# Decoder block: attention, context mixing and a routed expert feed-forward

A Trainium2 kernel in raw Bass, and a series of changes to it. Each change is traced through the code, then its result is given.

The kernel runs one instruction stream per engine and orders them by named semaphores. The first part walks over the `B` token blocks of 128 rows as a software pipeline: in step `i` the engines work on blocks `i` to `i - 4` at different stages, with matmul results in PSUM buffers such as `t0`, `tp`, `vp` and `qk_ps`. VectorE then builds routing tables, and the second part walks over slots of 128 gathered rows: in step `k` slot `k` is transposed, slot `k - 1` goes through the gate and up matmuls, and slot `k - 2` through the down matmul and an accumulating scatter. Expert weights arrive in `wraw` from the sync queue, and ScalarE and VectorE split them into high and low parts in the two-sided buffer `wexp` while the other side is in use. Counts on `wlo_ok`, `whi_ok`, `m_xg`, `m_xT`, `m_idg` and the like tell each engine when a buffer is full or free.

## The inputs

The reference program's inputs, by name, type and shape:

~~~text
x: float32 [16, 128, 512]
ctx_2048: float32 [16, 128, 512]
L0_attn_w_qkv: float32 [512, 1536]
L0_attn_w_proj: float32 [512, 512]
L0_xattn_w: float32 [512]
L0_xattn_u: float32 [512]
L0_ffn_Wg: float32 [8, 512]
L0_ffn_W1: float32 [8, 352, 512]
L0_ffn_W2: float32 [8, 352, 512]
L0_ffn_W3: float32 [8, 512, 352]
~~~

## The kernel

This version passes the check below. Parts that the changes do not touch are left out, as marked.

~~~python
from contextlib import ExitStack
import concourse.bass as bass
from concourse import mybir
F32 = mybir.dt.float32
F32R = mybir.dt.float32r
U32 = mybir.dt.uint32
I32 = mybir.dt.int32
ALU = mybir.AluOpType
ACT = mybir.ActivationFunctionType
AX_X = mybir.AxisListType.X
P = 128
D = 512
KD = D // P
H = 16
HD = D // H
HB = P // HD
NEG = -1e38
EPS = 1e-5
E = 8
FH = 352
KF = 3
W12 = KD * 2 * FH
WE = W12 + KF * D
NS = 40
WQ = WE // 4
SCALE = float(HD) ** -0.5
CONSTS = [("ident", P), ("cos", HD), ("sin", HD), ("iota", P), ("tri", P), ("ones", P), ("mask", P),
          ("thr", 15), ("tok", 32), ("spare", 1)]
def wait_prev(eng, sem, n):
    if isinstance(n, int) and n <= 0:
        return
    eng.wait_ge(sem, n)
def decoder(nc, x, ctxT, w_qkv, w_proj, wkv_wu, wgT, w_moe, consts, x3_dram, out):
    B = x.shape[0] // P
    with ExitStack() as ctx:
        def sb(name, shape, dt=F32):
            return ctx.enter_context(nc.sbuf_tensor(name, shape, dt))
        def ps(name, shape):
            return ctx.enter_context(nc.psum_tensor(name, shape, F32))
        def sem(name):
            return ctx.enter_context(nc.semaphore(name))
# ... lines 42 to 117 left out
        x3T = relu[:, 2]
        hsb = qT[:].rearrange("p k n -> p (k n)")[:, 0:KF * P]
        gsb = kT[:, 0:FH]
        ea = kk
        names = """const_in w_tab_in wg_in stats1 mean1 lnv1 rstd1_ok xn_ok xnT_ps xhi xlo q_ps k_ps v_ps
        rope_a rope_b rope_c qk_ok ropeq_read ropek_read v_ok qT_ps kT_ps qT_ok kb_ok zero_ok s_ps
        mx_ok nb_ok exp_ok pt_ps pt_ok pv_ps rinv_ok o_ok oT_ps ohi olo proj_ps x1_ok st2 mv2_ok
        ln2 rs2 kn_ok knT_ps kT_ok vT_in ev_ok tab_ok om_ok kk_ok dm_ok rla rlb ea_ok ez_ok p_ok q_ok ap_ok
        nd_ok lnd rd_ok y_ok yT_ps x2_ok st3 mv3_ok ln3 rs3 x3_ok x3_out ones_ok wsplit_act wsplit_dve
        out_done wlo_ok whi_ok x2_out spare_out x3T_ps x3T_ok sc_ps sc_ok top_ok oh_ok
        ds_ok e12_ok rk_ps sl_ok sel_ok inv_ps tab_set step m_idg m_xg m_xT m_xhi m_xlo m_gu m_silu m_h m_hT
        m_hhi m_hlo m_y m_yok m_sc held held_x held_y""".split()
        s = {n: sem(n) for n in names}
        x_in = [sem(f"x_in{g}") for g in range(4)]
        wq_in = [sem(f"wq_in{k}") for k in range(KD)]
        wp_in = sem("wp_in")
        wraw_in = [sem("wraw_in0"), sem("wraw_in1")]
        groups = [(0, 1), (1, 4), (4, 10), (10, B)]
        block = ctx.enter_context(nc.Block())
        def schedule(eng, body):
            for i in range(5):
                body(i, True, i >= 1, i >= 2, i >= 3, i >= 4)
            with eng.Fori(5, B) as i:
                body(i, True, True, True, True, True)
            for i in range(B, B + 4):
                body(i, False, i < B + 1, i < B + 2, i < B + 3, True)
        def slots(eng, body):
            n = eng.value_load(nslot[0:1, 0:1], min_val=E - 3, max_val=NS - 4) + 3
            for k in range(3):
                body(k, True, k >= 1, k >= 2)
            with eng.Fori(3, n) as k:
                body(k, True, True, True)
            body(n, False, True, True)
            body(n + 1, False, False, True)
        def split_next(eng, k, rest):
            code = eng.value_load(tab[0:1, 1, bass.ds(k - 2, 1)], min_val=8, max_val=8 * E + 7)
            for half in range(2):
                with eng.If((code >> half) & 1 == 1):
                    other = (code >> 2) & 1
                    nxt = code >> 3
                    if not rest and half == 0:
                        wait_prev(eng, s["m_y"], k - 2)
                    if not rest:
                        eng.wait_ge(wraw_in[half], 16 * nxt + 16)
                    for q in (2 * half, 2 * half + 1):
                        a = q * WQ
                        hi = wexp[:, bass.ds(other, 1), 0, a:a + WQ].rearrange("p o n -> p (o n)")
                        lo = wexp[:, bass.ds(other, 1), 1, a:a + WQ].rearrange("p o n -> p (o n)")
                        if rest:
                            eng.wait_ge(s["whi_ok"], 4 * nxt + q + 1)
                            nc.vector.tensor_tensor(lo, wraw[:, a:a + WQ], hi.bitcast(F32), ALU.subtract).then_inc(s["wlo_ok"], 1)
                        else:
                            nc.scalar.activation(hi, wraw[:, a:a + WQ], ACT.Copy).then_inc(s["whi_ok"], 1)
        sel_p = wexp[:, 1].rearrange("p s n -> p (s n)")[:, 0:2 * B * P].rearrange("p (a n) -> p a n", n=P)
        sel_v = wexp[:, 1].rearrange("p s n -> p (s n)")[:, 2 * B * P:2 * B * (P + 3 * NS)].rearrange(
            "p (a v n) -> p a v n", v=3, n=NS)
        pos = [0]
        def tmp(*shape):
            n = 1
            for d in shape:
                n *= d
            a = scratch[:, pos[0]:pos[0] + n]
            pos[0] += n
            if len(shape) == 1:
                return a
            names = "abcd"[:len(shape)]
            return a.rearrange(f"p ({' '.join(names)}) -> p {' '.join(names)}", **dict(zip(names, shape)))
# ... lines 185 to 191 left out
        def _(pool):
            def rotate(i, A, Bs, U, C, Ds):
                e = i - 4
                if Ds:
                    pool.wait_ge(s["rd_ok"], e + 1)
                    wait_prev(pool, s["yT_ps"], e)
                    nc.gpsimd.tensor_tensor(yT[:], apq[:, 0, :], rden[:], ALU.mult).then_inc(s["y_ok"], 1)
                if A:
                    for w, read in enumerate(("ropeq_read", "ropek_read")):
                        pool.wait_ge(s["rope_a"], 2 * i + w + 1)
                        pool.wait_ge(s[read], 2 * i + 2)
                        nc.gpsimd.tensor_tensor(qk[:, w, :], qk[:, w, :], rot[:, w, :], ALU.add).then_inc(s["qk_ok"], 1)
            schedule(pool, rotate)
            pool.wait_ge(s["x3_out"], 16 * B)
            pool.wait_ge(s["x2_out"], 16 * B)
            pool.wait_ge(s["spare_out"], 32)
            pool.wait_ge(s["tab_set"], 1)
            nc.gpsimd.memset(holdp[:], 0.0).then_inc(s["held"], 1)
            pool.wait_ge(s["held"], 1)
            def gather():
                nc.gpsimd.indirect_dma_start(xn[:], None, x3_dram, bass.IndirectOffsetOnAxis(ap=idg[:], axis=0)).then_inc(s["m_xg"], 16)
            pool.wait_ge(s["m_idg"], 1)
            gather()
            def carry(c, sem):
                nc.gpsimd.tensor_tensor(holdp[:, c:c + 1], holdp[:, 2:3], holdp[:, 2:3], ALU.add).then_inc(sem, 1)
            def moe(k, X, M1, M2):
                if X:
                    wait_prev(pool, s["held_x"], k)
                    pool.wait_ge(s["m_idg"], k + 2)
                    pool.wait_ge(s["m_xT"], k + 1)
                    carry(0, s["held_x"])
                    gather()
                if M2:
                    wait_prev(pool, s["held_y"], k - 2)
                    pool.wait_ge(s["m_yok"], k - 1)
                    carry(1, s["held_y"])
                    nc.gpsimd.indirect_dma_start(out, bass.IndirectOffsetOnAxis(ap=ids_out[:], axis=0), o_sb[:], None,
                                                 compute_op=ALU.add).then_inc(s["m_sc"], 16)
            slots(pool, moe)
            n = pool.value_load(nslot[0:1, 0:1], min_val=E - 3, max_val=NS - 4) + 3
            pool.wait_ge(s["m_sc"], 16 * n)
            pool.wait_ge(s["m_xg"], 16 * (n + 1))
        @block.sync
        def _(sp):
            sp.dma_start(cst[:], consts).then_inc(s["const_in"], 16)
            xv = x.rearrange("(b t) d -> t b d", t=P)
            sp.dma_start(xres[:, 0:1, :], xv[:, 0:1, :]).then_inc(x_in[0], 16)
            for k in range(KD):
                sp.dma_start(wqkv_raw[:, k, :], w_qkv[k * P:(k + 1) * P, :]).then_inc(wq_in[k], 16)
            sp.dma_start(wproj_raw, w_proj.rearrange("(k p) n -> p k n", p=P)).then_inc(wp_in, 16)
            sp.dma_start(wg_sb[:], wgT).then_inc(s["wg_in"], 16)
            sp.dma_start(wu_in[:], wkv_wu).then_inc(s["w_tab_in"], 16)
            for g, (a, b) in enumerate(groups[1:]):
                sp.dma_start(xres[:, a:b, :], xv[:, a:b, :]).then_inc(x_in[g + 1], 16)
            sp.wait_ge(s["zero_ok"], 1)
            sp.dma_start(x3_dram[B * P:B * P + P, :], o_sb[:]).then_inc(s["spare_out"], 16)
            sp.dma_start(out[B * P:B * P + P, :], o_sb[:]).then_inc(s["spare_out"], 16)
            def body(i, A, Bs, U, C, Ds):
                if C:
                    c = i - 3
                    wait_prev(sp, s["ev_ok"], c)
                    sp.dma_start(vT[:].rearrange("p (k t) -> p k t", k=KD), ctxT[bass.ds(c, 1)].rearrange("o p k t -> p (o k) t")).then_inc(s["vT_in"], 16)
                if Ds:
                    e = i - 4
                    sp.wait_ge(s["x2_ok"], e + 1)
                    sp.dma_start(out[bass.ds(e * P, P), :], xres[:, bass.ds(e, 1), :].rearrange("p o n -> p (o n)")).then_inc(s["x2_out"], 16)
                    sp.wait_ge(s["x3_ok"], e + 1)
                    sp.dma_start(x3_dram[bass.ds(e * P, P), :], x3n[:]).then_inc(s["x3_out"], 16)
            schedule(sp, body)
            sp.wait_ge(s["kT_ps"], B)
            for e in range(E):
                for half in range(2):
                    if e > 0:
                        sp.wait_ge(s["wlo_ok"], 4 * (e - 1) + 2 * half + 2)
                    a = 2 * half * WQ
                    sp.dma_start(wraw[:, a:a + 2 * WQ], w_moe[e][:, a:a + 2 * WQ]).then_inc(wraw_in[half], 16)
            sp.wait_ge(s["x2_out"], 16 * B)
            sp.wait_ge(s["x3_out"], 16 * B)
        @block.tensor
        def _(pe):
            def three(dst, k, hi, lo, w_hi, w_lo, first, last):
                pe.matmul(dst, hi[:, k, :], w_hi, start=first, stop=False)
                pe.matmul(dst, hi[:, k, :], w_lo, start=False, stop=False)
                return pe.matmul(dst, lo[:, k, :], w_hi, start=False, stop=last)
            def turn(dst, src):
                for k in range(KD):
                    mm = pe.transpose(dst[:, k * P:(k + 1) * P], src[:, k * P:(k + 1) * P], idm)
                return mm
            def project(dst, hi, lo, w_hi, w_lo, a):
                for k in range(KD):
                    mm = three(dst, k, hi, lo, w_hi[:, k, a:a + D], w_lo[:, k, a:a + D], k == 0, k == KD - 1)
                return mm
            pe.wait_ge(s["const_in"], 16)
            def body(i, A, Bs, U, C, Ds):
                t, u, c, e = i - 1, i - 2, i - 3, i - 4
                def score(j):
                    pe.matmul(so[:, j % 2, :], qT[:, j, :], kblk[:, j].rearrange("p r n -> p (r n)"),
                              start=True, stop=True).then_inc(s["s_ps"], 1)
                def turn_prob(j):
                    pe.wait_ge(s["exp_ok"], 4 * t + j + 1)
                    for r in range(HB):
                        mm = pe.transpose(tp[:, j % 2, r * P:(r + 1) * P], prob[:, HB * j + r, :], idm)
                    mm.then_inc(s["pt_ps"], 1)
                def pv(j):
                    for r in range(HB):
                        h = HB * j + r
                        a = (h % 8) * (HD + 1)
                        mm = pe.matmul(so[:, h // 8, a:a + HD + 1], probT[:, h, :], vext[:, h, :], start=True, stop=True)
                    mm.then_inc(s["pv_ps"], 1)
                if C:
                    pe.wait_ge(s["kn_ok"], c + 1)
                    if isinstance(i, int) and i <= 4:
                        pe.wait_ge(s["xlo"], i)
                    else:
                        pe.wait_ge(s["sc_ok"], e)
                    turn(t0[:], kn).then_inc(s["knT_ps"], 1)
                if Bs:
                    pe.wait_ge(s["qk_ok"], 2 * t + 2)
                    wait_prev(pe, s["pt_ok"], 4 * t)
                    turn(tp[:, 0, :], qk[:, 0, :]).then_inc(s["qT_ps"], 1)
                    turn(tp[:, 1, :], qk[:, 1, :]).then_inc(s["kT_ps"], 1)
                if Bs:
                    if isinstance(i, int) and i <= 2:
                        wait_prev(pe, s["v_ok"], t)
                    else:
                        pe.wait_ge(s["x1_ok"], i - 2)
                    project(vp[:], xnT_hi, xnT_lo, wqkv_hi, wqkv_lo, 2 * D).then_inc(s["v_ps"], 1)
                if A:
                    pe.wait_ge(s["xn_ok"], i + 1)
                    if C:
                        pe.wait_ge(s["kT_ok"], c + 1)
                    else:
                        wait_prev(pe, s["xlo"], i)
                    turn(t0[:], xn).then_inc(s["xnT_ps"], 1)
                if Bs:
                    pe.wait_ge(s["qT_ok"], t + 1)
                    pe.wait_ge(s["kb_ok"], 4 * t + 4)
                    wait_prev(pe, s["o_ok"], 2 * t)
                    score(0)
                    score(1)
                if U:
                    pe.wait_ge(s["o_ok"], 2 * u + 2)
                    if Bs:
                        pe.wait_ge(s["v_ok"], t + 1)
                    else:
                        pe.wait_ge(s["x1_ok"], u)
                    turn(vp[:], o_sb).then_inc(s["oT_ps"], 1)
                if A:
                    if isinstance(i, int) and i == 0:
                        pe.wait_ge(s["wsplit_dve"], KD)
                        pe.wait_ge(s["wsplit_act"], KD)
                    pe.wait_ge(s["xhi"], i + 1)
                    pe.wait_ge(s["xlo"], i + 1)
                    wait_prev(pe, s["ropeq_read"], 2 * i)
                    project(qk_ps[:, 0, :], xnT_hi, xnT_lo, wqkv_hi, wqkv_lo, 0).then_inc(s["q_ps"], 1)
                if Bs:
                    pe.wait_ge(s["exp_ok"], 4 * t + 1)
                    score(2)
                    turn_prob(0)
                    pe.wait_ge(s["exp_ok"], 4 * t + 2)
                    score(3)
                    turn_prob(1)
                if Ds:
                    pe.wait_ge(s["y_ok"], e + 1)
                    if A:
                        pe.wait_ge(s["xlo"], i + 1)
                    elif C:
                        pe.wait_ge(s["kT_ok"], c + 1)
                    else:
                        pe.wait_ge(s["sc_ok"], e)
                    turn(t0[:], yT).then_inc(s["yT_ps"], 1)
                if U:
                    if isinstance(i, int) and i == 2:
                        pe.wait_ge(s["wsplit_dve"], KD + 1)
                        pe.wait_ge(s["wsplit_act"], KD + 1)
                    pe.wait_ge(s["ohi"], u + 1)
                    pe.wait_ge(s["olo"], u + 1)
                    project(vp[:], oT_hi, oT_lo, wproj_hi, wproj_lo, 0).then_inc(s["proj_ps"], 1)
                if A:
                    wait_prev(pe, s["ropek_read"], 2 * i)
                for k in range(KD):
                    if A:
                        mm = three(qk_ps[:, 1, :], k, xnT_hi, xnT_lo, wqkv_hi[:, k, D:2 * D], wqkv_lo[:, k, D:2 * D],
                                   k == 0, k == KD - 1)
                        if k == KD - 1:
                            mm.then_inc(s["k_ps"], 1)
                    if Bs and k < 2:
                        if k == 0:
                            pe.wait_ge(s["exp_ok"], 4 * t + 3)
                        pe.wait_ge(s["pt_ok"], 4 * t + k + 1)
                        pv(k)
                if Bs:
                    pe.wait_ge(s["pt_ok"], 4 * t + 1)
                    turn_prob(2)
                    pe.wait_ge(s["pt_ok"], 4 * t + 2)
                    turn_prob(3)
                if Ds:
                    pe.wait_ge(s["x3_ok"], e + 1)
                    turn(t0[:], x3n).then_inc(s["x3T_ps"], 1)
                if Bs:
                    pe.wait_ge(s["pt_ok"], 4 * t + 3)
                    pv(2)
                if Ds:
                    if isinstance(i, int) and i == 4:
                        pe.wait_ge(s["wg_in"], 16)
                    pe.wait_ge(s["x3T_ok"], e + 1)
                    for k in range(KD):
                        mm = pe.matmul(t0[:, 0:E], x3T[:, k * P:(k + 1) * P], wg_sb[:, k, :], start=k == 0, stop=k == KD - 1)
                    mm.then_inc(s["sc_ps"], 1)
                if Bs:
                    pe.wait_ge(s["pt_ok"], 4 * t + 4)
                    pv(3)
            schedule(pe, body)
            pe.wait_ge(s["oh_ok"], 3)
            pe.matmul(t0[:, 0:P], at["tri"], picked, start=True, stop=True)
            pe.matmul(t0[:, P:2 * P], at["ones"], picked, start=True, stop=True).then_inc(s["rk_ps"], 1)
            pe.wait_ge(s["sel_ok"], 2)
            for a in range(2 * B):
# ... lines 410 to 413 left out
            def moe(k, X, M1, M2):
                if M1 or M2:
                    code = pe.value_load(tab[0:1, 0, bass.ds(k - 1, 1)], min_val=2, max_val=2 * E + 3)
                    par2 = code & 1
                    need = code >> 1
                    par1 = (need + 1) & 1
                if M2:
                    pe.wait_ge(s["m_h"], k - 1)
                    wait_prev(pe, s["m_hlo"], k - 2)
                    for f in range(KF):
                        n = min(P, FH - f * P)
                        mm = pe.transpose(vp[0:n, f * P:(f + 1) * P], hsb[:, f * P:f * P + n], idm)
                    mm.then_inc(s["m_hT"], 1)
                if X:
                    pe.wait_ge(s["m_xg"], 16 * (k + 1))
                    wait_prev(pe, s["m_xlo"], k)
                    turn(t0[:], xn).then_inc(s["m_xT"], 1)
                if M1:
                    pe.wait_ge(s["wlo_ok"], 4 * need)
                    pe.wait_ge(s["m_xlo"], k)
                    wait_prev(pe, s["m_h"], k - 1)
                    for g in range(2):
                        for f in range(KD):
                            a = f * 2 * FH + g * FH
                            w_hi = wexp[:, bass.ds(par1, 1), 0, a:a + FH].rearrange("p o n -> p (o n)")
                            w_lo = wexp[:, bass.ds(par1, 1), 1, a:a + FH].rearrange("p o n -> p (o n)")
                            mm = three(qk_ps[:, g, 0:FH], f, xnT_hi, xnT_lo, w_hi, w_lo, f == 0, f == KD - 1)
                    mm.then_inc(s["m_gu"], 1)
                if M2:
                    pe.wait_ge(s["m_hlo"], k - 1)
                    wait_prev(pe, s["m_yok"], k - 2)
                    for f in range(KF):
                        n = min(P, FH - f * P)
                        a = W12 + f * D
                        w_hi = wexp[0:n, bass.ds(par2, 1), 0, a:a + D].rearrange("p o n -> p (o n)")
                        w_lo = wexp[0:n, bass.ds(par2, 1), 1, a:a + D].rearrange("p o n -> p (o n)")
                        mm = three(tp[:, 0, :], f, oT_hi[0:n], oT_lo[0:n], w_hi, w_lo, f == 0, f == KF - 1)
                    mm.then_inc(s["m_y"], 1)
            slots(pe, moe)
        @block.scalar
        def _(act):
            nc.scalar.preload_act_table_set("natural_log_exp_and_others")
            for k in range(KD):
                act.wait_ge(wq_in[k], 16)
                nc.scalar.activation(wqkv_hi[:, k, :], wqkv_raw[:, k, :], ACT.Copy).then_inc(s["wsplit_act"], 1)
            act.wait_ge(wp_in, 16)
            nc.scalar.activation(wproj_hi, wproj_raw, ACT.Copy).then_inc(s["wsplit_act"], 1)
            for g, (a, b) in enumerate(groups):
                act.wait_ge(s["mean1"], b)
                nc.scalar.activation(ln1[:, a:b], mv1[:, a:b, 1], ACT.Ln, bias=eps_c[:, 0:1]).then_inc(s["lnv1"], 1)
                act.wait_ge(s["lnv1"], g + 1)
                nc.scalar.activation(rstd1[:, a:b], ln1[:, a:b], ACT.Exp, scale=-0.5).then_inc(s["rstd1_ok"], 1)
            def body(i, A, Bs, U, C, Ds):
                t, u, c, e = i - 1, i - 2, i - 3, i - 4
                def exps(j):
                    act.wait_ge(s["nb_ok"], 4 * t + j + 1)
                    wait_prev(act, s["pt_ps"], 4 * t + j - 3 if not isinstance(t, int) or t > 0 else 0)
                    for r in range(HB):
                        h = HB * j + r
                        a = nc.scalar.activation(prob[:, h, :], so[:, j % 2, r * P:(r + 1) * P], ACT.Exp,
                                                 bias=nb[:, h:h + 1], scale=SCALE)
                    a.then_inc(s["exp_ok"], 1)
                def take_prob(j):
                    act.wait_ge(s["pt_ps"], 4 * t + j + 1)
                    wait_prev(act, s["pv_ps"], 4 * t if not isinstance(t, int) or t > 0 else 0)
                    nc.scalar.activation(probT[:, HB * j:HB * j + HB, :].rearrange("p h n -> p (h n)"),
                                         tp[:, j % 2, :], ACT.Copy).then_inc(s["pt_ok"], 1)
                if C:
                    act.wait_ge(s["knT_ps"], c + 1)
                    wait_prev(act, s["kk_ok"], c)
                    nc.scalar.activation(kT[:], t0[:], ACT.Copy).then_inc(s["kT_ok"], 1)
                if Bs:
                    act.wait_ge(s["kT_ps"], t + 1)
                    if isinstance(i, int) and i == 1:
                        act.wait_ge(s["zero_ok"], 1)
                    for r in range(HB):
                        nc.scalar.activation(kblk[HD * r:HD * r + HD, :, r, :],
                                             tp[HD * r:HD * r + HD, 1, :].rearrange("p (k n) -> p k n", k=KD),
                                             ACT.Copy).then_inc(s["kb_ok"], 1)
                if Bs:
                    act.wait_ge(s["v_ps"], t + 1)
                    wait_prev(act, s["pv_ps"], 4 * t)
                    nc.scalar.activation(vext[:, :, 0:HD], vp[:].rearrange("p (h d) -> p h d", h=H),
                                         ACT.Copy).then_inc(s["v_ok"], 1)
                if A:
                    act.wait_ge(s["xnT_ps"], i + 1)
                    wait_prev(act, s["v_ps"], i)
                    nc.scalar.activation(xnT_hi[:].rearrange("p k n -> p (k n)"), t0[:], ACT.Copy).then_inc(s["xhi"], 1)
                if C:
                    act.wait_ge(s["dm_ok"], c + 1)
# ... lines 504 to 509 left out
                if U:
                    act.wait_ge(s["oT_ps"], u + 1)
                    wait_prev(act, s["proj_ps"], u)
                    nc.scalar.activation(oT_hi[:].rearrange("p k n -> p (k n)"), vp[:], ACT.Copy).then_inc(s["ohi"], 1)
                if C:
                    wait_prev(act, s["sc_ps"], c - 1)
                    nc.scalar.activation(relu[:, 2:4, :], kk[:], ACT.Relu).then_inc(s["rlb"], 1)
                if Bs:
# ... lines 518 to 546 left out
                if Ds:
                    act.wait_ge(s["x3T_ps"], e + 1)
                    wait_prev(act, s["sc_ps"], e)
                    if C:
                        act.wait_ge(s["ez_ok"], c + 1)
                    nc.scalar.activation(x3T, t0[:], ACT.Copy).then_inc(s["x3T_ok"], 1)
                if C:
                    act.wait_ge(s["nd_ok"], c + 1)
                    wait_prev(act, s["y_ok"], c)
                    nc.scalar.activation(rden[:], apq[:, 1, :], ACT.Ln).then_inc(s["lnd"], 1)
                    act.wait_ge(s["lnd"], c + 1)
                    nc.scalar.activation(rden[:], rden[:], ACT.Exp, scale=-1.0).then_inc(s["rd_ok"], 1)
            schedule(act, body)
            act.wait_ge(s["ds_ok"], 1)
            nc.scalar.activation(e12, ds12, ACT.Exp).then_inc(s["e12_ok"], 1)
            act.wait_ge(wraw_in[0], 16)
            act.wait_ge(wraw_in[1], 16)
            nc.scalar.activation(wexp[:, 0, 0, :], wraw[:], ACT.Copy).then_inc(s["whi_ok"], 4)
            act.wait_ge(s["tab_set"], 1)
            def moe(k, X, M1, M2):
                if M2:
                    act.wait_ge(s["m_hT"], k - 1)
                    wait_prev(act, s["m_y"], k - 2)
                    nc.scalar.activation(oT_hi[:, 0:KF, :].rearrange("p k n -> p (k n)"), vp[:, 0:KF * P],
                                         ACT.Copy).then_inc(s["m_hhi"], 1)
                    split_next(act, k, False)
                if M1:
                    act.wait_ge(s["m_gu"], k)
                    wait_prev(act, s["m_h"], k - 1)
                    nc.scalar.activation(gsb, qk_ps[:, 0, 0:FH], ACT.Silu).then_inc(s["m_silu"], 1)
                if X:
                    act.wait_ge(s["m_xT"], k + 1)
                    wait_prev(act, s["m_gu"], k)
                    nc.scalar.activation(xnT_hi[:].rearrange("p k n -> p (k n)"), t0[:], ACT.Copy).then_inc(s["m_xhi"], 1)
            slots(act, moe)
        @block.vector
        def _(dve):
# ... lines 584 to 589 left out
            for g, (lo, hi) in enumerate(groups):
# ... lines 591 to 595 left out
                if g == 0:
                    for k in range(KD):
                        dve.wait_ge(s["wsplit_act"], k + 1)
                        v.tensor_tensor(wqkv_lo[:, k, :], wqkv_raw[:, k, :], wqkv_hi[:, k, :].bitcast(F32),
                                        ALU.subtract).then_inc(s["wsplit_dve"], 1)
                    dve.wait_ge(s["wsplit_act"], KD + 1)
                    v.tensor_tensor(wproj_lo, wproj_raw, wproj_hi.bitcast(F32),
                                    ALU.subtract).then_inc(s["wsplit_dve"], 1)
            dve.wait_ge(s["w_tab_in"], 16)
            v.tensor_copy(wtab[:, 0], wu_in[:, 0, :].rearrange("p (k o) -> p k o", o=1).broadcast_to([P, KD, P])).then_inc(s["tab_ok"], 1)
# ... lines 606 to 611 left out
            def normalise(dst, src, mean, rstd):
                return v.tensor_scalar(dst, src, mean, rstd, ALU.subtract, ALU.mult)
            def body(i, A, Bs, U, C, Ds):
                t, u, c, e = i - 1, i - 2, i - 3, i - 4
                def maxes(j):
                    dve.wait_ge(s["s_ps"], 4 * t + j + 1)
                    v.tensor_reduce(mx[:, HB * j:HB * j + HB], so[:, j % 2, :].rearrange("p (r n) -> p r n", r=HB),
                                    AX_X, ALU.max).then_inc(s["mx_ok"], 1)
                    dve.wait_ge(s["mx_ok"], 4 * t + j + 1)
                    v.tensor_scalar(nb[:, HB * j:HB * j + HB], mx[:, HB * j:HB * j + HB], -SCALE, None,
                                    ALU.mult).then_inc(s["nb_ok"], 1)
                def rope(w, ready, read):
                    dve.wait_ge(s[ready], i + 1)
                    wait_prev(dve, s["qk_ok"], 2 * i)
                    src = qk_ps[:, w, :].rearrange("p (h d) -> p h d", h=H)
                    cosb = cos_sb.rearrange("p (o d) -> p o d", o=1).broadcast_to([P, H, HD])
                    v.tensor_tensor(rot[:, w, :].rearrange("p (h d) -> p h d", h=H), src, cosb,
                                    ALU.mult).then_inc(s["rope_a"], 1)
                    s4 = qk_ps[:, w, :].rearrange("p (h d two) -> p h d two", h=H, two=2)
                    d4 = qk[:, w, :].rearrange("p (h d two) -> p h d two", h=H, two=2)
                    for a in range(2):
                        sn = sin_sb.rearrange("p (o d two) -> p o d two", o=1, two=2)[:, :, :, a].broadcast_to([P, H, HD // 2])
                        v.tensor_tensor(d4[:, :, :, a], s4[:, :, :, 1 - a], sn, ALU.mult).then_inc(s[read], 1)
                if A:
# ... lines 636 to 639 left out
                    wait_prev(dve, s["xnT_ps"], i)
                    normalise(xn[:], xres[:, bass.ds(i, 1), :].rearrange("p o n -> p (o n)"), mv1[:, bass.ds(i, 1), 0], rstd1[:, bass.ds(i, 1)]).then_inc(s["xn_ok"], 1)
                if Bs:
                    dve.wait_ge(s["qT_ps"], t + 1)
                    v.tensor_copy(qT[:].rearrange("p k n -> p (k n)"), tp[:, 0, :]).then_inc(s["qT_ok"], 1)
                if C:
                    dve.wait_ge(s["kT_ok"], c + 1)
# ... lines 647 to 737 left out
            def then(ins):
                nstep[0] += 1
                ins.then_inc(s["step"], 1)
                dve.wait_ge(s["step"], nstep[0])
# ... lines 742 to 754 left out
            for a in range(2):
                v.tensor_tensor(oh[:, a], expert.broadcast_to([P, B, E]),
                                idxf[:, a].rearrange("p (b o) -> p b o", o=1).broadcast_to([P, B, E]), ALU.is_equal).then_inc(s["oh_ok"], 1)
            dve.wait_ge(s["oh_ok"], 2)
            v.tensor_tensor(picked3, oh[:, 0], oh[:, 1], ALU.add).then_inc(s["oh_ok"], 1)
            dve.wait_ge(s["e12_ok"], 1)
            den, pk = tmp(B), tmp(2, B)
# ... lines 762 to 820 left out
            then(v.tensor_scalar(tab[:, 1, :], tab[:, 0, :], 1, None, ALU.bitwise_and))
            then(v.tensor_copy(odd, tab[:, 1, :]))
            then(v.scalar_tensor_tensor(out=own, in0=es, scalar=8.0, in1=half2, op0=ALU.mult, op1=ALU.add))
            then(v.tensor_scalar(own, own, 12.0, None, ALU.add))
            then(v.scalar_tensor_tensor(out=tab[:, 1, :], in0=odd, scalar=-4.0, in1=own, op0=ALU.mult, op1=ALU.add))
            v.tensor_scalar(tab[:, 0, 0:1], es[:, 0:1], 2.0, 2.0, ALU.mult, ALU.add)
            then(v.tensor_scalar(own, es, 2.0, 2.0, ALU.mult, ALU.add))
            then(v.tensor_tensor(tab[:, 0, 1:NS], odd[:, 0:NS - 1], own[:, 1:NS], ALU.add))
            v.tensor_scalar(nslot[:, 0:1], last[:, E - 1:E], -3.0, None, ALU.add)
            dve.wait_ge(s["whi_ok"], 4)
            v.tensor_tensor(wexp[:, 0, 1, :], wraw[:], wexp[:, 0, 0, :].bitcast(F32), ALU.subtract).then_inc(s["wlo_ok"], 4)
            dve.wait_ge(s["inv_ps"], 1)
            inv, pad = tmp(3, NS), tmp(NS)
            then(v.tensor_copy(inv, vp[:, 0:3 * NS].rearrange("p (v n) -> p v n", v=3)))
            v.tensor_tensor(w_sb[:], inv[:, 1], inv[:, 2], ALU.add)
            then(v.tensor_scalar(pad, inv[:, 0], 0.0, at["spare"], ALU.is_equal, ALU.mult))
            then(v.scalar_tensor_tensor(out=ids_sb[:], in0=inv[:, 0], scalar=-1.0, in1=pad, op0=ALU.add, op1=ALU.add))
            v.tensor_copy(idg[:], ids_sb[:, 0:1]).then_inc(s["m_idg"], 1)
            v.memset(hold[:], 0.0).then_inc(s["tab_set"], 1)
            dve.wait_ge(s["tab_set"], 1)
            def moe(k, X, M1, M2):
                if X:
                    dve.wait_ge(s["m_xg"], 16 * (k + 1))
                    v.tensor_scalar(idg[:], ids_sb[:, bass.ds(k + 1, 1)], 0.0, None, ALU.add).then_inc(s["m_idg"], 1)
                if M2:
                    dve.wait_ge(s["m_hhi"], k - 1)
                    v.tensor_tensor(oT_lo[:, 0:KF, :].rearrange("p k n -> p (k n)"), vp[:, 0:KF * P],
                                    oT_hi[:, 0:KF, :].rearrange("p k n -> p (k n)").bitcast(F32), ALU.subtract).then_inc(s["m_hlo"], 1)
                    split_next(dve, k, True)
                if M1:
                    dve.wait_ge(s["m_silu"], k)
                    wait_prev(dve, s["m_hT"], k - 1)
                    v.tensor_tensor(hsb[:, 0:FH], qk_ps[:, 1, 0:FH], gsb, ALU.mult).then_inc(s["m_h"], 1)
                if X:
                    dve.wait_ge(s["m_xhi"], k + 1)
                    v.tensor_tensor(xnT_lo[:].rearrange("p k n -> p (k n)"), t0[:],
                                    xnT_hi[:].rearrange("p k n -> p (k n)").bitcast(F32), ALU.subtract).then_inc(s["m_xlo"], 1)
                if M2:
                    dve.wait_ge(s["m_y"], k - 1)
                    wait_prev(dve, s["m_sc"], 16 * (k - 2))
                    v.tensor_scalar(ids_out[:], ids_sb[:, bass.ds(k - 2, 1)], 0.0, None, ALU.add)
                    v.tensor_scalar(o_sb[:], tp[:, 0, :], w_sb[:, bass.ds(k - 2, 1)], None, ALU.mult).then_inc(s["m_yok"], 1)
            slots(dve, moe)
def kernel(**inputs):
# ... lines 865 to 868 left out
    T, DM, HW = 128, 512, 32
    a = {n: np.ascontiguousarray(v) for n, v in inputs.items()}
    NB = a["x"].shape[0]
# ... lines 872 to 875 left out
    NE, FF, KB = a["L0_ffn_W1"].shape[0], a["L0_ffn_W1"].shape[1], DM // 128
# ... lines 877 to 886 left out
    consts = {
        "ident": np.eye(128), "cos": np.repeat(np.cos(angle), 2, axis=-1), "sin": sin, "iota": col(row),
        "tri": np.triu(np.ones((128, 128)), 1), "ones": np.ones((128, 128)),
        "mask": col(np.tile(np.arange(NB) > 0, NE)), "thr": col(128 * np.arange(1, NB)),
        "tok": row[:, None] + 1 + 128 * np.tile(np.arange(NB), 2)[None, :], "spare": NB * T + 1 + row[:, None],
# ... lines 892 to 902 left out
    args = [nc.dram_tensor(n, v.shape, mybir.dt.from_np(v.dtype), kind="ExternalInput").ap() for n, v in arrays.items()]
    x3 = nc.dram_tensor("x3n_rows", (NB * T + 128, DM), F32).ap()
    out = nc.dram_tensor("y_out", (NB * T + 128, DM), F32, kind="ExternalOutput").ap()
# ... lines 906 to 909 left out
~~~

## The check

Each version is built for the chip and then run in the instruction-level simulator with its race detector on. The run must end, and the outputs must be finite and agree with the reference within bounds. A version can fail by a data race (a PSUM bank conflict among them), a semaphore race, a deadlock, NaN or inf, wrong values, a read of memory that it has not written, or a refusal by the build. The simulator fills memory that was never written with NaN and refuses most reads of bytes that still belong to an earlier tile.

## Change 1, to the kernel above

~~~diff
--- before.py
+++ after.py
@@ -22,7 +22,7 @@
 W12 = KD * 2 * FH
 WE = W12 + KF * D
 NS = 40
-WQ = WE // 4
+WH = WE // 2
 SCALE = float(HD) ** -0.5
 CONSTS = [("ident", P), ("cos", HD), ("sin", HD), ("iota", P), ("tri", P), ("ones", P), ("mask", P),
           ("thr", 15), ("tok", 32), ("spare", 1)]
@@ -124,14 +124,13 @@
         mx_ok nb_ok exp_ok pt_ps pt_ok pv_ps rinv_ok o_ok oT_ps ohi olo proj_ps x1_ok st2 mv2_ok
         ln2 rs2 kn_ok knT_ps kT_ok vT_in ev_ok tab_ok om_ok kk_ok dm_ok rla rlb ea_ok ez_ok p_ok q_ok ap_ok
         nd_ok lnd rd_ok y_ok yT_ps x2_ok st3 mv3_ok ln3 rs3 x3_ok x3_out ones_ok wsplit_act wsplit_dve
-        out_done wlo_ok whi_ok x2_out spare_out x3T_ps x3T_ok sc_ps sc_ok top_ok oh_ok
+        out_done wraw_in wlo_ok whi_ok x2_out spare_out x3T_ps x3T_ok sc_ps sc_ok top_ok oh_ok
         ds_ok e12_ok rk_ps sl_ok sel_ok inv_ps tab_set step m_idg m_xg m_xT m_xhi m_xlo m_gu m_silu m_h m_hT
         m_hhi m_hlo m_y m_yok m_sc held held_x held_y""".split()
         s = {n: sem(n) for n in names}
         x_in = [sem(f"x_in{g}") for g in range(4)]
         wq_in = [sem(f"wq_in{k}") for k in range(KD)]
         wp_in = sem("wp_in")
-        wraw_in = [sem("wraw_in0"), sem("wraw_in1")]
         groups = [(0, 1), (1, 4), (4, 10), (10, B)]
         block = ctx.enter_context(nc.Block())
         def schedule(eng, body):
@@ -155,19 +154,17 @@
                 with eng.If((code >> half) & 1 == 1):
                     other = (code >> 2) & 1
                     nxt = code >> 3
-                    if not rest and half == 0:
-                        wait_prev(eng, s["m_y"], k - 2)
-                    if not rest:
-                        eng.wait_ge(wraw_in[half], 16 * nxt + 16)
-                    for q in (2 * half, 2 * half + 1):
-                        a = q * WQ
-                        hi = wexp[:, bass.ds(other, 1), 0, a:a + WQ].rearrange("p o n -> p (o n)")
-                        lo = wexp[:, bass.ds(other, 1), 1, a:a + WQ].rearrange("p o n -> p (o n)")
-                        if rest:
-                            eng.wait_ge(s["whi_ok"], 4 * nxt + q + 1)
-                            nc.vector.tensor_tensor(lo, wraw[:, a:a + WQ], hi.bitcast(F32), ALU.subtract).then_inc(s["wlo_ok"], 1)
-                        else:
-                            nc.scalar.activation(hi, wraw[:, a:a + WQ], ACT.Copy).then_inc(s["whi_ok"], 1)
+                    a = half * WH
+                    hi = wexp[:, bass.ds(other, 1), 0, a:a + WH].rearrange("p o n -> p (o n)")
+                    lo = wexp[:, bass.ds(other, 1), 1, a:a + WH].rearrange("p o n -> p (o n)")
+                    if rest:
+                        eng.wait_ge(s["whi_ok"], 2 * nxt + half + 1)
+                        nc.vector.tensor_tensor(lo, wraw[:, a:a + WH], hi.bitcast(F32), ALU.subtract).then_inc(s["wlo_ok"], 1)
+                    else:
+                        if half == 0:
+                            wait_prev(eng, s["m_y"], k - 2)
+                            eng.wait_ge(s["wraw_in"], 16 * (nxt + 1))
+                        nc.scalar.activation(hi, wraw[:, a:a + WH], ACT.Copy).then_inc(s["whi_ok"], 1)
         sel_p = wexp[:, 1].rearrange("p s n -> p (s n)")[:, 0:2 * B * P].rearrange("p (a n) -> p a n", n=P)
         sel_v = wexp[:, 1].rearrange("p s n -> p (s n)")[:, 2 * B * P:2 * B * (P + 3 * NS)].rearrange(
             "p (a v n) -> p a v n", v=3, n=NS)
@@ -260,11 +257,8 @@
             schedule(sp, body)
             sp.wait_ge(s["kT_ps"], B)
             for e in range(E):
-                for half in range(2):
-                    if e > 0:
-                        sp.wait_ge(s["wlo_ok"], 4 * (e - 1) + 2 * half + 2)
-                    a = 2 * half * WQ
-                    sp.dma_start(wraw[:, a:a + 2 * WQ], w_moe[e][:, a:a + 2 * WQ]).then_inc(wraw_in[half], 16)
+                wait_prev(sp, s["wlo_ok"], 2 * e)
+                sp.dma_start(wraw[:], w_moe[e]).then_inc(s["wraw_in"], 16)
             sp.wait_ge(s["x2_out"], 16 * B)
             sp.wait_ge(s["x3_out"], 16 * B)
         @block.tensor
@@ -429,7 +423,7 @@
                     wait_prev(pe, s["m_xlo"], k)
                     turn(t0[:], xn).then_inc(s["m_xT"], 1)
                 if M1:
-                    pe.wait_ge(s["wlo_ok"], 4 * need)
+                    pe.wait_ge(s["wlo_ok"], 2 * need)
                     pe.wait_ge(s["m_xlo"], k)
                     wait_prev(pe, s["m_h"], k - 1)
                     for g in range(2):
@@ -559,9 +553,8 @@
             schedule(act, body)
             act.wait_ge(s["ds_ok"], 1)
             nc.scalar.activation(e12, ds12, ACT.Exp).then_inc(s["e12_ok"], 1)
-            act.wait_ge(wraw_in[0], 16)
-            act.wait_ge(wraw_in[1], 16)
-            nc.scalar.activation(wexp[:, 0, 0, :], wraw[:], ACT.Copy).then_inc(s["whi_ok"], 4)
+            act.wait_ge(s["wraw_in"], 16)
+            nc.scalar.activation(wexp[:, 0, 0, :], wraw[:], ACT.Copy).then_inc(s["whi_ok"], 2)
             act.wait_ge(s["tab_set"], 1)
             def moe(k, X, M1, M2):
                 if M2:
@@ -827,8 +820,8 @@
             then(v.tensor_scalar(own, es, 2.0, 2.0, ALU.mult, ALU.add))
             then(v.tensor_tensor(tab[:, 0, 1:NS], odd[:, 0:NS - 1], own[:, 1:NS], ALU.add))
             v.tensor_scalar(nslot[:, 0:1], last[:, E - 1:E], -3.0, None, ALU.add)
-            dve.wait_ge(s["whi_ok"], 4)
-            v.tensor_tensor(wexp[:, 0, 1, :], wraw[:], wexp[:, 0, 0, :].bitcast(F32), ALU.subtract).then_inc(s["wlo_ok"], 4)
+            dve.wait_ge(s["whi_ok"], 2)
+            v.tensor_tensor(wexp[:, 0, 1, :], wraw[:], wexp[:, 0, 0, :].bitcast(F32), ALU.subtract).then_inc(s["wlo_ok"], 2)
             dve.wait_ge(s["inv_ps"], 1)
             inv, pad = tmp(3, NS), tmp(NS)
             then(v.tensor_copy(inv, vp[:, 0:3 * NS].rearrange("p (v n) -> p v n", v=3)))
@@ -840,7 +833,7 @@
             dve.wait_ge(s["tab_set"], 1)
             def moe(k, X, M1, M2):
                 if X:
-                    dve.wait_ge(s["m_xg"], 16 * (k + 1))
+                    dve.wait_ge(s["m_xT"], k + 1)
                     v.tensor_scalar(idg[:], ids_sb[:, bass.ds(k + 1, 1)], 0.0, None, ALU.add).then_inc(s["m_idg"], 1)
                 if M2:
                     dve.wait_ge(s["m_hhi"], k - 1)
~~~

The change loads each expert's weights with one DMA on a single `wraw_in` semaphore, splits them in halves rather than quarters with rescaled counts, and makes VectorE's `idg` rewrite wait on `m_xT` instead of `m_xg`. Two things are to be checked: whether every `whi_ok` and `wlo_ok` threshold matches two increments per expert and every `wraw_in` threshold one DMA per expert, and whether the `m_xT` wait covers the gather's read of `idg` without a circular wait.

The first copy adds 2 to `whi_ok` and the first subtract adds 2 to `wlo_ok`; each later half adds 1 to each. Expert `nxt` thus owns counts `2 * nxt + 1` and `2 * nxt + 2`, and VectorE's wait `2 * nxt + half + 1` names its half. `tab[:, 0, :]` holds `2 * es + 2` plus a parity bit, so `need` is the expert's number plus one and `2 * need` covers both its halves. The sync queue holds load `e` until `wlo_ok` is `2 * e`, so a single load is outstanding and `16 * (nxt + 1)` means that it has landed.

TensorE's `turn(t0[:], xn)` in step `k` waits for `m_xg` at `16 * (k + 1)`. So `m_xT` at `k + 1` includes the end of gather `k`, which has read `idg`.

That step's earlier TensorE waits are `m_h` at `k - 1`, `m_hlo` at `k - 2` and `m_xlo` at `k`, all raised by VectorE in step `k - 1`. Gather `k` needs `m_idg` at `k + 1`, also from step `k - 1`. Every dependency lies before VectorE's step `k`, so no circle closes.

Verdict: it passes the check.

Result: the version passed the check.

## Change 2, to the kernel above

~~~diff
--- before.py
+++ after.py
@@ -218,7 +218,6 @@
                 if X:
                     wait_prev(pool, s["held_x"], k)
                     pool.wait_ge(s["m_idg"], k + 2)
-                    pool.wait_ge(s["m_xT"], k + 1)
                     carry(0, s["held_x"])
                     gather()
                 if M2:
~~~

The change removes GpSimd's wait on `m_xT` in the `X` branch of its `moe`, so the next `gather()` is held only by `held_x` and `m_idg`. Two things are to be checked: whether `m_idg` reaching `k + 2` implies that TensorE's `turn(t0[:], xn)` has finished reading `xn`, and whether `idg` holds the next slot's indices when `gather()` reads it.

VectorE raises `m_idg` to `k + 2` with its rewrite of `idg`, and the only wait in front of that rewrite in step `k` is `dve.wait_ge(s["m_xg"], 16 * (k + 1))`. TensorE's `turn(t0[:], xn)` waits for the same count. The landing of gather `k` releases both, and neither waits for the other. `held_x` is raised only by GpSimd's own `carry`.

Take `k` = 0. Gather 0 brings `m_xg` to 16. VectorE writes column 1 into `idg` and `m_idg` becomes 2. GpSimd skips `wait_prev` on `held_x` at 0, passes `m_idg` at 2, runs `carry` and issues gather 1, whose destination is `xn[:]`. TensorE's four transposes of slot 0 out of `xn` may be unfinished or not yet begun, and no semaphore places them before that write.

The second place holds. `m_idg` at 2 follows the write of column 1, and the next rewrite waits for `m_xg` at 32, the end of gather 1. The race is on `xn`: the transposes of slot 0 can pick up rows of slot 1.

Verdict: it fails with a data race.

Result: the version failed with a data race.

~~~text
RaceCondition: Single-core race (core 0)
WRITE(xn) without proper synchronization with prior op READ(xn) which is PE instruction #1891, but this WRITE is only synchronized with PE instructions through #1890. The current op is SDMA packets on SWDGE queue 0 (qPoolDynamic) engines 0,1,2,3,4,5,6,7,8,9,10,11,12,13,14,15 (#1 on engine 0).
Prior Instruction I-1331 :  PE Matmult wait:S[m_xg]>=16 out=[dt.float32@t0_set:[[512, 128], [1, 128]]] in=[dt.float32@cst_set:[[752, 128], [1, 128]], dt.float32@xn_set:[[512, 128], [1, 128]]] start_tensor_calc=True stop_tensor_calc=True is_transpose=True tile_size=(128, 128) tile_position=(0, 0) 
[cut]
~~~

## Change 3, on top of change 1

~~~diff
--- before.py
+++ after.py
@@ -215,7 +215,6 @@
                 if X:
                     wait_prev(pool, s["held_x"], k)
                     pool.wait_ge(s["m_idg"], k + 2)
-                    pool.wait_ge(s["m_xT"], k + 1)
                     carry(0, s["held_x"])
                     gather()
                 if M2:
~~~

The change removes GpSimd's wait on `m_xT` in the `X` branch of its `moe`, which leaves `held_x` and `m_idg` in front of the next `gather()`. Two things are to be checked: whether `m_idg` reaching `k + 2` implies that TensorE's `turn(t0[:], xn)` has finished reading `xn`, and whether each rewrite of `idg` comes after the earlier gather has read it.

In the version it starts from, VectorE's rewrite of `idg` stands behind `dve.wait_ge(s["m_xT"], k + 1)`, and only that rewrite raises `m_idg` to `k + 2`. The matching `m_xT` increment hangs on the last of the four transposes in `turn(t0[:], xn)`. The Trainium skill, on its page "TensorE: Matmul & The Clock Gate", states that matmuls complete in program order, so the last transpose covers the other three. GpSimd's `pool.wait_ge(s["m_idg"], k + 2)` therefore already contains the end of the read of `xn`, and gather `k + 1` may overwrite it.

For `idg`, the same `m_xT` wait reaches back to TensorE's wait for `m_xg` at `16 * (k + 1)`. Gather `k + 1` is issued only later, so that count consists of gathers 0 to `k` in full, and gather `k` has finished with its indices before the rewrite. Gather `k + 1` then follows `m_idg` at `k + 2` and reads the new column.

The chain runs from gather `k + 1` to `m_idg`, `m_xT` and gather `k`, and ends at gather 0, released by `m_idg` at 1. It never turns back on itself.

Verdict: it passes the check.

Result: the version passed the check.

## Change 4, to the kernel above

~~~diff
--- before.py
+++ after.py
@@ -298,13 +298,25 @@
                         a = (h % 8) * (HD + 1)
                         mm = pe.matmul(so[:, h // 8, a:a + HD + 1], probT[:, h, :], vext[:, h, :], start=True, stop=True)
                     mm.then_inc(s["pv_ps"], 1)
-                if C:
+                def turn_kn(c):
                     pe.wait_ge(s["kn_ok"], c + 1)
-                    if isinstance(i, int) and i <= 4:
-                        pe.wait_ge(s["xlo"], i)
+                    if isinstance(i, int) and i > B:
+                        pe.wait_ge(s["pt_ok"], 4 * B)
+                        pe.wait_ge(s["kT_ok"], c)
+                        turn(tp[:, 0, :], kn).then_inc(s["knT_ps"], 1)
                     else:
-                        pe.wait_ge(s["sc_ok"], e)
-                    turn(t0[:], kn).then_inc(s["knT_ps"], 1)
+                        if isinstance(i, int) and i <= 4:
+                            pe.wait_ge(s["xlo"], i)
+                        else:
+                            pe.wait_ge(s["sc_ok"], e)
+                        turn(t0[:], kn).then_inc(s["knT_ps"], 1)
+                last = isinstance(i, int) and i == B + 1
+                if last:
+                    pe.wait_ge(s["o_ok"], 2 * u + 2)
+                    pe.wait_ge(s["x1_ok"], u)
+                    turn(vp[:], o_sb).then_inc(s["oT_ps"], 1)
+                if C and not (isinstance(i, int) and i == B + 2):
+                    turn_kn(c)
                 if Bs:
                     pe.wait_ge(s["qk_ok"], 2 * t + 2)
                     wait_prev(pe, s["pt_ok"], 4 * t)
@@ -329,12 +341,9 @@
                     wait_prev(pe, s["o_ok"], 2 * t)
                     score(0)
                     score(1)
-                if U:
+                if U and not last:
                     pe.wait_ge(s["o_ok"], 2 * u + 2)
-                    if Bs:
-                        pe.wait_ge(s["v_ok"], t + 1)
-                    else:
-                        pe.wait_ge(s["x1_ok"], u)
+                    pe.wait_ge(s["v_ok"], t + 1)
                     turn(vp[:], o_sb).then_inc(s["oT_ps"], 1)
                 if A:
                     if isinstance(i, int) and i == 0:
@@ -355,7 +364,7 @@
                     pe.wait_ge(s["y_ok"], e + 1)
                     if A:
                         pe.wait_ge(s["xlo"], i + 1)
-                    elif C:
+                    elif Bs:
                         pe.wait_ge(s["kT_ok"], c + 1)
                     else:
                         pe.wait_ge(s["sc_ok"], e)
@@ -367,6 +376,8 @@
                     pe.wait_ge(s["ohi"], u + 1)
                     pe.wait_ge(s["olo"], u + 1)
                     project(vp[:], oT_hi, oT_lo, wproj_hi, wproj_lo, 0).then_inc(s["proj_ps"], 1)
+                if last:
+                    turn_kn(B - 1)
                 if A:
                     wait_prev(pe, s["ropek_read"], 2 * i)
                 for k in range(KD):
~~~

The change reorders TensorE's drain steps: at `i == B + 1` it transposes `o_sb` first and both remaining `kn` blocks there, with `kn` transposes past `B` going to `tp[:, 0, :]`. Two things are to be checked: whether ScalarE's copy into `kT` reads the buffer that each `turn_kn` wrote, and whether `turn_kn(B - 1)` waits only on increments the other engines reach without TensorE's later work.

ScalarE's copy is untouched: once `knT_ps` reaches `c + 1` and `kk_ok` reaches `c` it runs `nc.scalar.activation(kT[:], t0[:], ACT.Copy)`, always from `t0`. `tok` has 32 columns for two sets of blocks, so `B` is 16. At `i` = 17, `c` is 14 and the branch `i > B` puts `kn` into `tp[:, 0, :]`, yet raises `knT_ps` to 15. ScalarE then reads a `t0` that never received this `kn`.

In that step `e` is 13 and `Bs` is False, so `turn(t0[:], yT)` waits for `y_ok` at 14 and `sc_ok` at 13, no longer for `kT_ok`. `y_ok` at 14 needs `rd_ok` at 14, which ScalarE raises in step 16; `sc_ok` at 13 belongs to block 12. TensorE's write of `t0` and ScalarE's read are unordered on one PSUM bank.

`turn_kn(B - 1)` waits for `pt_ok` at 64, from step 16, and `kT_ok` at 15, but stands after the `yT` transposes and orders nothing for them. The wrong contents of `kT` are a second fault, met later because outputs are compared after the run.

Verdict: it fails with a data race.

Result: the version failed with a data race.

~~~text
PsumBankConflict: PSUM bank conflict (core 0): Activation READ(t0) and the earlier PE WRITE(t0) both use PSUM bank 0, partitions 0-31, and nothing orders them: the earlier instruction is PE instruction #1808 and engine Activation is only synchronized with PE instructions through #1804. Two engines may not access one 2048-byte PSUM bank within the same 32-partition quadrant at the same time, reads included and whether or not their bytes overlap (here partitions 0-127 on PE and 0-127 on Activation): the bank is one single-ported RAM per partition and the hardware does not arbitrate. On trn2 the NEFF runs to completion and NRT reports TRAINIUM_NC_ERROR_TYPE_PSUM_COLLISION (NRT_EXEC_COMPLETED_WITH_ERR, code 1004), a colliding read can return corrupted data and a colliding Activation or DVE write is mostly dropped; measured for every pairing of a PE write, an Activation read or write and a DVE read or write in one block, clean across quadrants and across banks. Order the two with a semaphore wait, or put them on different banks. (neuron-cc's scheduler fences such pairs, in a pass concourse does not run; Tile serializes the accesses to each PSUM bank.)
[cut]
~~~

## Change 5, to the kernel above

This one passes the check and is taken as given; later changes start from it.

~~~diff
--- before.py
+++ after.py
@@ -124,7 +124,7 @@
         mx_ok nb_ok exp_ok pt_ps pt_ok pv_ps rinv_ok o_ok oT_ps ohi olo proj_ps x1_ok st2 mv2_ok
         ln2 rs2 kn_ok knT_ps kT_ok vT_in ev_ok tab_ok om_ok kk_ok dm_ok rla rlb ea_ok ez_ok p_ok q_ok ap_ok
         nd_ok lnd rd_ok y_ok yT_ps x2_ok st3 mv3_ok ln3 rs3 x3_ok x3_out ones_ok wsplit_act wsplit_dve
-        out_done wlo_ok whi_ok x2_out spare_out x3T_ps x3T_ok sc_ps sc_ok top_ok oh_ok
+        out_done wraw_in wlo_ok whi_ok x2_out spare_out x3T_ps x3T_ok sc_ps sc_ok top_ok oh_ok
         ds_ok e12_ok rk_ps sl_ok sel_ok inv_ps tab_set step m_idg m_xg m_xT m_xhi m_xlo m_gu m_silu m_h m_hT
         m_hhi m_hlo m_y m_yok m_sc held held_x held_y""".split()
         s = {n: sem(n) for n in names}
~~~

## Change 6, on top of change 5

~~~diff
--- before.py
+++ after.py
@@ -131,7 +131,6 @@
         x_in = [sem(f"x_in{g}") for g in range(4)]
         wq_in = [sem(f"wq_in{k}") for k in range(KD)]
         wp_in = sem("wp_in")
-        wraw_in = [sem("wraw_in0"), sem("wraw_in1")]
         groups = [(0, 1), (1, 4), (4, 10), (10, B)]
         block = ctx.enter_context(nc.Block())
         def schedule(eng, body):
@@ -158,7 +157,7 @@
                     if not rest and half == 0:
                         wait_prev(eng, s["m_y"], k - 2)
                     if not rest:
-                        eng.wait_ge(wraw_in[half], 16 * nxt + 16)
+                        eng.wait_ge(s["wraw_in"], 32 * nxt + 16 * half + 16)
                     for q in (2 * half, 2 * half + 1):
                         a = q * WQ
                         hi = wexp[:, bass.ds(other, 1), 0, a:a + WQ].rearrange("p o n -> p (o n)")
@@ -264,7 +263,7 @@
                     if e > 0:
                         sp.wait_ge(s["wlo_ok"], 4 * (e - 1) + 2 * half + 2)
                     a = 2 * half * WQ
-                    sp.dma_start(wraw[:, a:a + 2 * WQ], w_moe[e][:, a:a + 2 * WQ]).then_inc(wraw_in[half], 16)
+                    sp.dma_start(wraw[:, a:a + 2 * WQ], w_moe[e][:, a:a + 2 * WQ]).then_inc(s["wraw_in"], 16)
             sp.wait_ge(s["x2_out"], 16 * B)
             sp.wait_ge(s["x3_out"], 16 * B)
         @block.tensor
@@ -559,8 +558,7 @@
             schedule(act, body)
             act.wait_ge(s["ds_ok"], 1)
             nc.scalar.activation(e12, ds12, ACT.Exp).then_inc(s["e12_ok"], 1)
-            act.wait_ge(wraw_in[0], 16)
-            act.wait_ge(wraw_in[1], 16)
+            act.wait_ge(s["wraw_in"], 32)
             nc.scalar.activation(wexp[:, 0, 0, :], wraw[:], ACT.Copy).then_inc(s["whi_ok"], 4)
             act.wait_ge(s["tab_set"], 1)
             def moe(k, X, M1, M2):
~~~

The change replaces the two semaphores of the list `wraw_in` by the single `s["wraw_in"]`, which the DMAs of both halves of `wraw` increment, with thresholds recomputed as running totals. Two things are to be checked: whether a total of `32 * nxt + 16 * half + 16` can be reached only once that half has landed, and whether the `wlo_ok` waits on the sync queue keep the two halves' DMAs from being in flight together.

Each half's load adds 16, so loads landing strictly in turn give totals of 16, 32, 48 and 64. ScalarE's first wait, for 32, is the full sum of expert 0's two loads, and expert 1's loads wait for `wlo_ok`, which comes after that copy. For expert 1, half 0, the wait is `32 * 1 + 16 * 0 + 16`, which is 48. It means that half 0 has landed only if half 1 contributes nothing before then.

On the sync queue, with `e` = 1, half 0 waits for `wlo_ok` at 2 and half 1 for 4. VectorE's first subtract covers all of `wraw` and ends in `.then_inc(s["wlo_ok"], 4)`. That one increment satisfies both waits, and the queue issues both loads without waiting for the first to land.

The Trainium skill, "DMA: Bandwidth & Descriptors", says that a load's 16 is counted by engines that finish independently. Eight from each load also make 48. ScalarE's wait can thus be completed by either load, and its copy of half 0 may read columns of `wraw` that still hold expert 0.

Verdict: it fails with a semaphore race.

Result: the version failed with a semaphore race.

~~~text
SemaphoreRace: Activation (I-2752) waits for semaphore $176 wraw_in >= 48, which can be met by SP (I-316) (incremented it to 48) and also by SP (I-318) (incremented it to 64): on hardware the wait may pass after either.
~~~
